# A change to a kernel

A Trainium2 kernel in raw Bass. Each change is traced through the code before it is run; then its result is given, and at the end why.

## The inputs

From the reference program:

~~~python
kernel_name = 'mk_macaron_d2_jaxref_r8_5c6e75'
~~~

The reference program's inputs, by name, type and shape:

~~~text
L0_attn_x: float32 [8, 512, 128]
L0_attn_A: float32 [32, 32]
L0_attn_Bm: float32 [32, 32]
L0_attn_C: float32 [128, 32]
L0_attn_D: float32 [128]
L0_attn_W_in: float32 [32, 128]
L0_attn_b_in: float32 [32]
L0_ffn_gate_w: float32 [8, 128]
L0_ffn_w1: float32 [8, 128, 512]
L0_ffn_b1: float32 [8, 512]
L0_ffn_w2: float32 [8, 512, 128]
L0_ffn_b2: float32 [8, 128]
L1_attn_w_qkv: float32 [128, 384]
L1_attn_w_out: float32 [128, 128]
L1_ffn_ln_gamma: float32 [128]
L1_ffn_ln_beta: float32 [128]
L1_ffn_mu: float32 [128, 16, 16]
L1_ffn_scale: float32 [1]
L1_ffn_w1: float32 [16, 128, 32]
L1_ffn_b1: float32 [16, 32]
L1_ffn_w2: float32 [16, 32, 128]
L1_ffn_b2: float32 [16, 128]
~~~

## The kernel

This version passes the check below. Parts that the changes do not touch are left out, as marked.

~~~python
from contextlib import ExitStack
import concourse.bass as bass
import numpy as np
from concourse import mybir
F32 = mybir.dt.float32
BF16 = mybir.dt.bfloat16
I32 = mybir.dt.int32
ALU = mybir.AluOpType
ACT = mybir.ActivationFunctionType
AX = mybir.AxisListType
P = 128
B, S, D = 8, 512, 128
T = B * S // P
TB = S // P
N = 32
# ... lines 16 to 23 left out
H, DH = 16, 8
Q_PART, K_PART = (0, 0, 1, 0, 2, 1), (0, 1, 0, 2, 0, 1)
STACK = DH * len(Q_PART)
E_AT = (0, 512, 1024, 896)
E_LEN = 1280
BIG = 1e30
MINUS_ONES = float(np.array([0xBF80BF80], np.uint32).view(np.float32)[0])
STACKS = 4
# ... lines 32 to 36 left out
R_COS, R_SIN, R_MQ, R_ALL = 0, S, 2 * S, 3 * S
# ... lines 38 to 67 left out
    def __init__(self, engine, sem, n=0):
        self.engine, self.sem, self.n = engine, sem, n
# ... lines 70 to 78 left out
def build(nc, a, consts, rotary, out, xhat_dram, yrow_dram, stages="fsf"):
    ctx = ExitStack()
    with ctx:
        def sb(name, shape, dt=F32):
            return ctx.enter_context(nc.sbuf_tensor(name, shape, dt))
        def sem(name):
            return ctx.enter_context(nc.semaphore(name))
        psum = ctx.enter_context(nc.psum_tensor("psum", [P, 8 * 512], F32))
        bank = [psum[:, 512 * i:512 * i + 512] for i in range(8)]
# ... lines 88 to 90 left out
        ident = cst[:, C_ID:C_ID + P]
# ... lines 92 to 98 left out
        xT = sb("xT", [P, 2, S])
        arena = sb("arena", [P, 2 * B * S])
        arena2 = sb("arena2", [P, 10752])
        arena3 = sb("arena3", [P, 2 * TB * E_LEN])
        arena4 = sb("arena4", [P, 8192])
        def carve(area, at, shape, dt=F32):
# ... lines 105 to 185 left out
        cos, sin = rot[:, R_COS:R_COS + S], rot[:, R_SIN:R_SIN + S]
        mask = rot[:, R_MQ:R_MQ + S]
        masked_scores = cst[:, C_EM:C_EM + S].bitcast(BF16).rearrange("p (i s) -> p i s", i=2)
        ident_bf = sb("ident_bf", [P, P], BF16)
        wqkv = sb("wqkv", [P, 3 * D])
        wqk = sb("wqk", [P, 2, P])
        wqk_turned = sb("wqk_turned", [P, 2, P])
        wout = sb("wout", [P, D])
        q_stack = [carve(arena, 2048 * i, (H // 2, S), BF16) for i in range(STACKS)]
        k_stack = [carve(arena2, 2048 * i, (H // 2, S), BF16) for i in range(STACKS)]
        prob_e = [carve(arena3, TB * E_LEN * i, (TB, E_LEN)) for i in range(2)]
        v_aug = [carve(arena4, 2048 * i, (TB, H, 32)) for i in range(2)]
        o_t = [carve(arena4, 4096 + 2048 * i, (TB, S)) for i in range(2)]
        raw = sb("raw", [P, 2, S])
        swapped = carve(arena2, 8192, (2, S))
        cut = sb("cut", [P, 2, 3, S], BF16)
# ... lines 202 to 204 left out
        m_rows = carve(arena2, 10240, (2, S), BF16)[0:3 * H // 2]
        o_den = sb("o_den", [P, H])
        o_tok = carve(arena2, 9216, (TB, D))
        o_hd = arena2[:, 9728:9728 + S]
        attw_in, att_w = sem("attw_in"), sem("att_w")
# ... lines 210 to 218 left out
        x_done = [sem(f"x_done{i}") for i in range(len(stages) + 1)]
# ... lines 220 to 276 left out
        def setup_vector(dve, chain):
# ... lines 278 to 283 left out
            if "f" in stages:
                dve.wait_ge(bias_in, 16)
                v, left = bsplit[:, 0, :], bsplit[:, 1, :]
                part = [bparts[:, r, :] for r in range(3)]
# ... lines 288 to 292 left out
        def scan_setup_scalar(act):
# ... lines 294 to 296 left out
            for j in range(NJ):
                rows = cols = slice(N * j, N * j + N)
# ... lines 299 to 347 left out
        GT = 8
        GROUPS = T // GT
# ... lines 350 to 375 left out
        def stats_root(act, n, g):
            if n == len(stages) or ("root", n, g) in taken:
                return
            taken.add(("root", n, g))
            c = slice(GT * g, GT * g + GT)
            act.wait_ge(var_sem, GROUPS * n + g + 1)
            nc.scalar.activation(st[:, 8, c], st[:, 7, c], ACT.Sqrt).then_inc(root_sem, 1)
# ... lines 383 to 392 left out
        def stats_after(dve, n, g):
            stats_take(dve, n, g)
            if g:
                stats_finish(dve, n, g - 1)
            if g == GROUPS - 1:
                stats_finish(dve, n, g)
# ... lines 399 to 408 left out
        def normalise_vector(dve, n, s, at, g, stored=None, stored_at=None):
# ... lines 410 to 419 left out
        def normalise_scalar(act, n, s, at, stored=None, stored_at=None):
            def tiles(g):
# ... lines 422 to 446 left out
        def ffn(n):
# ... lines 448 to 452 left out
            def sync(sp):
                rows = xhat_dram.rearrange("(t p) d -> p t d", p=P)
# ... lines 455 to 465 left out
            def vector(dve):
# ... lines 467 to 474 left out
                top, esum, prob, first, dest, lane, row = (r_t[:, k, :] for k in range(7))
# ... lines 476 to 491 left out
                cnt, tiles, tiles_to, cnt_to, r_a, r_b, off = (r_e[:, k, :] for k in range(7))
# ... lines 493 to 530 left out
                nc.vector.scalar_tensor_tensor(scatter_row[:], token, -1.0, pad, ALU.add, ALU.add).then_inc(s["rows_ready"], 1)
# ... lines 532 to 542 left out
                def result(j, k, used):
# ... lines 544 to 546 left out
                    nc.vector.tensor_copy(yg[:, k % 3, :], bank[6 + k % 2][:, 0:D]).then_inc(s["y_ready"], 1)
# ... lines 548 to 557 left out
                for g in range(GROUPS):
                    dve.wait_ge(back[g], at["back"][g] + 16)
                    for t in range(GT * g, GT * g + GT):
                        nc.vector.scalar_tensor_tensor(x[:, t, :], yback[:, t, :], prob[:, t:t + 1], x[:, t, :],
                                                       ALU.mult, ALU.add).then_inc(x_done[n + 1], 1)
                    stats_after(dve, n + 1, g)
            def scalar(act):
# ... lines 565 to 571 left out
                def tokens(j, k):
                    act.wait_ge(s["g_turned"], at["g_turned"] + j + 1)
                    nc.scalar.copy(xgT[:, k % 2, :], bank[k % 2][:, 0:P]).then_inc(s["xgT"], 1)
                def hidden(j, k):
                    act.wait_ge(s["h_mm"], at["h_mm"] + j + 1)
                    nc.scalar.copy(hid[:, k % 2, :], bank[2 + k % 2][:]).then_inc(s["h_out"], 1)
# ... lines 578 to 586 left out
            def tensor(pe):
                if n == stages.index("f"):
                    pe.wait_ge(placed_w, 1)
                for i in range(GROUPS):
                    for h in range(2):
                        for k in range(TB):
                            wait_normed(pe, s, at, GT * i + TB * h + k)
                            pe.transpose(bank[h][:, k * P:k * P + P], xh[:, 4 * h + k, :], ident).then_inc(s["turned"], 1)
# ... lines 595 to 622 left out
                def turn_in(j, k, have):
                    pe.wait_ge(gathered[k % AHEAD], at["gathered"][k % AHEAD] + have)
                    pe.transpose(bank[k % 2][:, 0:P], xg[:, k % AHEAD, :], ident).then_inc(s["g_turned"], 1)
# ... lines 626 to 682 left out
        def scan(n):
            s = {k: sem(f"s{n}_{k}") for k in (
# ... lines 685 to 687 left out
            def vector(dve):
                for g in range(2):
                    dve.wait_ge(s["ub_mm"], g + 1)
                    nc.vector.tensor_copy(half(state, g), bank[4 + g][:]).then_inc(s["level_done"], 1)
                for l in range(LEVELS):
                    for g in range(2):
                        dve.wait_ge(s["level_mm"], 2 * l + g + 1)
                        dve.wait_ge(s["level_done"], 2 * l + g + 1)
                        nc.vector.tensor_tensor(half(state, g), half(state, g), bank[6 + g][:], ALU.add).then_inc(s["level_done"], 1)
                for b in range(B):
                    dve.wait_ge(s["y_mm"], b + 1)
                    dve.wait_ge(s["d_added"], b + 1)
                    tiles = x[:, TB * b:TB * b + TB, :].rearrange("p t d -> p (t d)")
                    nc.vector.tensor_tensor(tiles, tiles, bank[4 + b % 4][:], ALU.add).then_inc(x_done[n + 1], TB)
                    if b % 2:
                        stats_after(dve, n + 1, b // 2)
            def half(v, g):
                return v[:, 4 * g:4 * g + 4, :].rearrange("p b c -> p (b c)")
            def gpsimd(pool):
                pool.wait_ge(scanw_in, 16 * (2 + 3 * NJ))
                for b in range(B):
                    wait_normed(pool, s, at, TB * b + TB - 1)
                    tiles = x[:, TB * b:TB * b + TB, :]
                    pool.tensor_tensor(tiles, tiles, d_rep[:].unsqueeze(1).to_broadcast([P, TB, D]), ALU.add).then_inc(s["d_added"], 1)
            def scalar(act):
                normalise_scalar(act, n, s, at)
                act.wait_ge(scanw_in, 16 * (2 + 3 * NJ))
                for g in range(2):
                    act.wait_ge(s["u_mm"], 4 * g + 4)
                    nc.scalar.activation(half(u1, g), bank[2 + g][:], ACT.Identity, bias=b_in[:, 0:1]).then_inc(s["u_kept"], 1)
            def tensor(pe):
                for g in range(2):
                    for i in range(2):
                        for h in range(2):
                            for k in range(TB):
                                wait_normed(pe, s, at, 16 * g + 8 * i + 4 * h + k)
                                pe.transpose(bank[h][:, k * P:k * P + P], xh[:, 4 * h + k, :], ident).then_inc(s["turned"], 1)
# ... lines 725 to 730 left out
                for g in range(2):
                    pe.wait_ge(s["u_kept"], g + 1)
                    pe.matmul(bank[4 + g][:], bm_diag[:], half(u1, g), start=True, stop=True).then_inc(s["ub_mm"], 1)
                for l in range(LEVELS):
                    step = 1 << l
                    for g in range(2):
                        pe.wait_ge(s["level_done"], 2 * l + g + 1)
                        to = bank[6 + g][:].rearrange("p (b c) -> p b c", b=4)
# ... lines 739 to 746 left out
                for b in range(B):
# ... lines 748 to 751 left out
                    if b >= 4:
                        pe.wait_ge(x_done[n + 1], TB * (b - 3))
# ... lines 754 to 761 left out
        mix_sems = {k: sem(f"m_{k}") for k in MIX_COUNTS}
        def mix(n):
            s, at = mix_sems, {k: v * stages[:n].count("m") for k, v in MIX_COUNTS.items()}
            def centre_vector(dve, g):
                dve.wait_ge(ready_sem, GROUPS * n + g + 1)
                for t in range(GT * g + BY_ACT, GT * g + GT):
                    nc.vector.tensor_scalar(xn[:, t, :], x[:, t, :], mean[:, t:t + 1], rstd[:, t:t + 1],
                                            ALU.subtract, ALU.mult).then_inc(s["centered_v"], 1)
            after_finish[n] = centre_vector
            def vector(dve):
# ... lines 772 to 775 left out
                for b in range(B):
                    dve.wait_ge(s["scaled"], at["scaled"] + b + 1)
                    tiles = xn[:, TB * b:TB * b + TB, :]
                    nc.vector.tensor_tensor(tiles, tiles, beta[:].unsqueeze(1).to_broadcast([P, TB, D]), ALU.add).then_inc(s["xn"], 1)
                norm, unit = st[:, 3, :], st[:, 4, :]
                for half in range(2):
                    c = slice(T // 2 * half, T // 2 * half + T // 2)
                    dve.wait_ge(s["norm_sqrt"], at["norm_sqrt"] + half + 1)
                    chain(nc.vector.tensor_scalar(norm[:, c], st[:, 2, c], 1e-12, None, ALU.max))
                    chain(nc.vector.reciprocal(unit[:, c], norm[:, c]))
                    nc.vector.tensor_scalar(unit[:, c], unit[:, c], mscale[:, 0:1], None, ALU.mult).then_inc(s["unit_ready"], 1)
# ... lines 787 to 802 left out
                def keep_in(b):
                    dve.wait_ge(s["in_mm"], at["in_mm"] + b + 1)
                    dve.wait_ge(s["weights"], at["weights"] + b + 1)
                    for j in range(2):
                        nc.vector.tensor_scalar(slot_in[:, j, :], bank[1][:, j * D:j * D + D], inv_d[:, bass.ds(b, 1), j:j + 1], None,
                                                ALU.mult).then_inc(s["in_kept"], 1)
# ... lines 809 to 816 left out
                step(0, 0)
                with dve.Fori(0, 3) as i:
                    step(2 * i + 1, 1)
                    step(2 * i + 2, 0)
                keep_c(7)
                keep_d(7, 1)
                keep_in(7)
# ... lines 824 to 829 stand in the diff
                        nc.vector.tensor_tensor(slot_out[:, h, 4 * j:4 * j + 4, :], bank[2 + 2 * h + j][:].rearrange("p (b d) -> p b d", b=4),
                                                mb2[:, h, :].unsqueeze(1).to_broadcast([P, 4, D]), ALU.add).then_inc(s["out_kept"], 1)
                for b in range(B):
                    dve.wait_ge(s["y_mm"], at["y_mm"] + b + 1)
                    for k in range(TB):
                        t = TB * b + k
                        nc.vector.scalar_tensor_tensor(x[:, t, :], bank[Y_BANK[b % 4]][:, k * D:k * D + D], inv_c[:, t:t + 1], x[:, t, :],
                                                       ALU.mult, ALU.add).then_inc(x_done[n + 1], 1)
                    if b % 2:
                        stats_after(dve, n + 1, b // 2)
            Y_BANK = (6, 0, 1, 4)
            def gpsimd(pool):
                pool.wait_ge(mixw_in, MIXW)
                for b in range(B):
# ... lines 844 to 848 left out
                    tiles = xn[:, TB * b:TB * b + TB, :]
                    pool.tensor_tensor(tiles, tiles, gamma[:].unsqueeze(1).to_broadcast([P, TB, D]), ALU.mult).then_inc(s["scaled"], 1)
                def units(b):
                    pool.wait_ge(s["unit_ready"], at["unit_ready"] + b // (B // 2) + 1)
                    h = b % 2
                    tiles = slice(TB * b, TB * b + TB)
                    if b >= 2:
                        pool.wait_ge(s["turned"], at["turned"] + TB * (b - 1))
                    pool.tensor_tensor(xh[:, TB * h:TB * h + TB, :], xn[:, tiles, :], st[:, 4, tiles].unsqueeze(2).to_broadcast([P, TB, D]),
                                       ALU.mult).then_inc(s["unit"], 1)
# ... lines 859 to 861 left out
            def scalar(act):
                def centre(g):
                    act.wait_ge(ready_sem, GROUPS * n + g + 1)
# ... lines 865 to 867 left out
                def squares(half):
# ... lines 869 to 874 left out
                    act.wait_ge(s["squared"], at["squared"] + T // 2 * half + T // 2)
                    c = slice(T // 2 * half, T // 2 * half + T // 2)
                    nc.scalar.activation(st[:, 2, c], st[:, 5, c], ACT.Sqrt).then_inc(s["norm_sqrt"], 1)
                def copy_xT(b, h):
                    act.wait_ge(s["turned"], at["turned"] + TB * b + TB)
                    nc.scalar.copy(xT[:, h, :], bank[0][:]).then_inc(s["xT_ready"], 1)
# ... lines 881 to 891 left out
                def keep_c(b):
                    act.wait_ge(s["turn_c0"], at["turn_c0"] + b + 1)
                    nc.scalar.copy(combT[:, 0, bass.ds(b, 1), :], bank[6][:]).then_inc(s["kept_c0"], 1)
                def keep_d(b, h):
                    act.wait_ge(s["turn_d0"], at["turn_d0"] + b + 1)
                    nc.scalar.copy(disp[:, h, 0:2, :].rearrange("p k s -> p (k s)"), bank[6][:]).then_inc(s["kept_d0"], 1)
                def keep_slots(b):
                    act.wait_ge(s["in_turned"], at["in_turned"] + b + 1)
                    nc.scalar.copy(slotT[:, :, bass.ds(b, 1), :], bank[1][:, SLOTS:].rearrange("p (e s) -> p e s", e=ME)).then_inc(s["slotT"], 1)
# ... lines 901 to 935 left out
            def tensor(pe):
# ... lines 937 to 940 left out
                def turn_tokens(b, h):
# ... lines 942 to 944 left out
                    for k in range(TB):
                        pe.transpose(bank[0][:, k * P:k * P + P], xh[:, TB * h + k, :], ident).then_inc(s["turned"], 1)
# ... lines 947 to 955 left out
                def logits_d(b, h):
                    if later(b):
                        pe.wait_ge(s["exp_d"], at["exp_d"] + 2 * b)
                    for j in range(2):
                        pe.matmul(bank[4 + j][:], mu[:, j * P:j * P + P], xT[:, h, :], start=True, stop=True).then_inc(s["logit_d"], 1)
# ... lines 961 to 1024 left out
                for h in range(2):
                    pe.wait_ge(s["h_gelu"], at["h_gelu"] + MG * (2 * h + 2))
                    for j in range(2):
                        for b in range(4 * j, 4 * j + 4):
                            for g in (2 * h, 2 * h + 1):
                                r = 64 * (g % 2)
                                last = pe.matmul(bank[2 + 2 * h + j][r:r + 64, (b % 4) * D:(b % 4) * D + D],
# ... lines 1032 to 1034 left out
                for b in range(B):
                    if b >= 4:
                        pe.wait_ge(x_done[n + 1], TB * (b - 3))
                    for k in range(TB):
                        for j in range(2):
                            last = pe.matmul(bank[Y_BANK[b % 4]][:, k * D:k * D + D], combT[:, j, b, k * P:k * P + P], slot_out[:, j, b, :],
                                             start=(j == 0), stop=(j == 1))
                    last.then_inc(s["y_mm"], 1)
            return dict(sync=lambda sp: None, vector=vector, scalar=scalar, tensor=tensor, gpsimd=gpsimd)
        def attention(n):
            s = {k: sem(f"a{n}_{k}") for k in (
                "normed misc_mm misc_read max_mm max_read exp_mm lower_mm "
# ... lines 1047 to 1070 stand in the diff
            for i in BODIES:
                for slot, step, b in JOBS[i]:
                    ORDER[step, b] = len(ORDER)
            def jobs_at(i, hh):
# ... lines 1075 to 1082 stand in the diff
            PAIRS = H // 2
            def max_head(hh):
# ... lines 1085 to 1098 stand in the diff
                            pe.wait_ge(s["normed"], TB * b + k + 1)
                            last = pe.transpose(to[:, k * P:k * P + P], xh[:, 4 * (b % 2) + k, :], ident)
                    elif step[0] in "ps":
                        w = wqk if step[0] == "p" else wqk_turned
                        last = pe.matmul(to[:], w[:, int(step[1]), :], xT[:, b % 2, :], start=True, stop=True)
                    elif step == "v":
                        for k in range(TB):
                            last = pe.matmul(to[:, k * P:k * P + P], xT[:, b % 2, k * P:k * P + P], wqkv[:, 2 * D:], start=True, stop=True)
                    elif step[0] == "m":
                        half = int(step[1])
                        pe.wait_ge(s["m_steps"], 4 * (2 * b + half + 1))
                        for k in range(TB):
                            last = pe.transpose(to[0:3 * HALF, :].bitcast(BF16)[:, k * P:k * P + P],
                                                m_cut[:, half, k].rearrange("p a c h -> p (a c h)"), ident_bf[:])
                    elif step[0] == "n":
# ... lines 1114 to 1124 left out
                def maxima(b, hh, unit, k, last):
                    number = 3 * (H * b + hh) + unit
                    to = bank[number % 2]
                    a, h = max_head(hh)
                    rows = slice(64 * a, 64 * a + STACK)
                    col = 3 * P if k == 0 else 0
                    if k == MAX_UNITS[unit][0] and number >= 2:
                        pe.wait_ge(s["max_read"], number - 1)
# ... lines 1133 to 1136 left out
                def exponents(b, hh, k, last):
                    a, h = exp_head(hh)
                    if k == 2:
                        number = N_UNITS * b + 3 * (hh // 2) + 2
                        to = bank[2 + 2 * (number % 2)][:, 2 * P * a:2 * P * a + 2 * P]
                        first = a == 0
                    else:
                        number = N_UNITS * b + 3 * (hh // 2) + hh % 2
                        b0 = 2 + 2 * (number % 2)
                        to = {0: bank[b0][:], 1: bank[b0 + 1][:, 0:3 * P], 3: bank[b0 + 1][:, 3 * P:]}[k]
                        first = k == 0
                    if first and number >= 2:
                        pe.wait_ge(s["prob"], number - 1)
                    if k == 2 and a == 1:
                        pe.wait_ge(s["lower_mm"], PAIRS * b + hh // 2 + 1)
                    rows = slice(64 * a, 64 * a + STACK + 3)
                    mm = pe.matmul(to, k_stack[b % STACKS][rows, h, k * P:k * P + P], q_stack[b % STACKS][rows, h, k * P:], start=True, stop=True)
                    if k == 2 and a == 0:
                        mm.then_inc(s["lower_mm"], 1)
                    if last:
                        mm.then_inc(s["exp_mm"], 1)
                def sums(b, g, blocks):
                    number = TB * b + g
                    if blocks[0] == 0:
                        pe.wait_ge(s["masked"], PAIRS * b + 2 * g + 2)
                        pe.wait_ge(s["values"], b + 1)
                        if number:
                            pe.wait_ge(s["sums_read"], number)
                    for k in blocks:
                        for j in range(4):
                            a, h = exp_head(4 * g + j)
                            last = pe.matmul(bank[6][32 * j:32 * j + 32, k * P:], v_aug[b % 2][:, k, HALF * a + h, :],
                                             prob_e[g % 2][:, j, E_AT[k]:E_AT[k] + S - k * P], start=(k == 0), stop=(k == TB - 1))
# ... lines 1170 to 1172 left out
                    found = group_of(i, hh)
                    if found and (hh % 4, turn) in SUM_AT:
                        sums(*found, SUM_AT[hh % 4, turn])
                    if turn == (1 if hh % 2 == 0 else 2):
                        for step, b, m in jobs_at(i, hh):
                            job(step, b, m)
                for i in BODIES:
                    if maxing(i):
# ... lines 1181 to 1223 stand in the diff
                    for unit, blocks in enumerate(MAX_UNITS):
                        number = 3 * (H * b + hh) + unit
                        frm = bank[number % 2]
                        dve.wait_ge(s["max_mm"], number + 1)
                        if number >= 2:
                            dve.wait_ge(s["max_read"], number - 1)
                        for k in blocks:
                            col = 3 * P if k == 0 else 0
                            n_keys = (k + 1) * P
                            last = nc.vector.tensor_tensor_reduce(masked_scores[:, number % 2, col:col + n_keys], frm[:, col:col + n_keys], mask[:, S - n_keys:],
                                                                  1.0, -3e38, ALU.add, ALU.max, row_max[:, b % 2, k, head:head + 1])
                        last.then_inc(s["max_read"], 1)
                        after_unit(unit)
                def cut_maxima(b, half, step):
                    m_steps = Chain(dve, s["m_steps"], 4 * (2 * b + half) + step)
                    v = row_max[:, b % 2].rearrange("p k (a h) -> p k a h", a=2)[:, :, :, QUARTER * half:QUARTER * half + QUARTER]
                    c = [m_cut[:, half, :, :, r, :] for r in range(3)]
                    if step == 0:
                        dve.wait_ge(s["max_read"], 3 * (H * b + HALF * half + HALF))
                        m_steps.mark(nc.vector.tensor_copy(c[0], v))
                    elif step == 1:
                        m_steps.sync()
                        m_steps.mark(nc.vector.tensor_tensor(m_left[:], v, c[0], ALU.subtract))
                    elif step == 2:
                        m_steps.sync()
                        m_steps.mark(nc.vector.tensor_copy(c[1], m_left[:]))
                    else:
                        m_steps.sync()
                        m_steps.mark(nc.vector.tensor_tensor(c[2], m_left[:], c[1], ALU.subtract))
                def job(step, b, m):
                    if step[0] == "s":
                        r = int(step[1])
# ... lines 1256 to 1268 stand in the diff
                                                o_den[:].rearrange("p (h a) -> p h a", a=2).unsqueeze(3).to_broadcast([P, HALF, 2, DH]),
                                                ALU.mult).then_inc(s["misc_read"], 1)
# ... lines 1271 to 1288 stand in the diff
                            elif hh == 0 and i:
                                cut_maxima(i - 1, 1, unit + 1)
                        if maxing(i):
                            row_maxima(i, hh, after_unit)
                            if hh % HALF == HALF - 1:
                                cut_maxima(i, hh // HALF, 0)
                        elif hh == 0 and maxing(i - 1):
                            for unit in range(3):
# ... lines 1297 to 1299 left out
                stats_after(dve, n + 1, GROUPS - 1)
            def scalar(act):
                def normalise(b):
                    if b >= 2:
                        act.wait_ge(s["misc_mm"], ORDER["xt", b - 2] + 1)
                    if b == 2:
                        act.wait_ge(ready_sem, GROUPS * n + GROUPS)
# ... lines 1307 to 1310 left out
                def exponentials(b, g, unit, hh):
                    number = N_UNITS * b + unit
                    act.wait_ge(s["exp_mm"], number + 1)
                    j = hh % 4
                    if unit % 3 < 2:
                        frm = psum_pair[number % 2]
                        to = prob_e[g % 2][:, j, 0:2 * S]
                    else:
                        frm = bank[2 + 2 * (number % 2)][:].rearrange("p (h c) -> p h c", h=2)
                        to = prob_e[g % 2][:, j - 1:j + 1, E_AT[2]:E_AT[2] + 2 * P]
                    nc.scalar.activation(to, frm, ACT.Exp, scale=DH ** -0.5).then_inc(s["prob"], 1)
# ... lines 1322 to 1351 stand in the diff
                normalise(0)
                normalise(1)
# ... lines 1354 to 1380 stand in the diff
                elif n:
# ... lines 1382 to 1393 stand in the diff
                def causal(b, pair):
                    pool.wait_ge(s["prob"], N_UNITS * b + 3 * pair + 3)
                    g, j = pair // 2, 2 * (pair % 2)
                    for head in (j, j + 1):
                        blocks = prob_e[g % 2][:, head, 0:E_AT[2] + P].rearrange("p (k c) -> p k c", c=P)[:, 0:9:4, :]
                        pool.affine_select(blocks, blocks, pattern=[[0, 3], [1, P]], compare_op=ALU.is_ge, fill=0.0,
                                           base=0, channel_multiplier=-1)
# ... lines 1401 to 1425 stand in the diff
                for op in range(first, last):
# ... lines 1427 to 1433 stand in the diff
                        if b:
                            engine.wait_ge(stack_in[m], STACK_DMAS * b)
                        issue.tensor_tensor(part[0], v, w, ALU.add).then_inc(turned_in[m], 1)
                    elif op == 2:
                        issue.tensor_tensor(v, v, w, ALU.add).then_inc(turned_in[m], 1)
                    elif op == 3:
                        issue.tensor_tensor(part[1], v, part[0], ALU.subtract).then_inc(turned_in[m], 1)
                    elif op == 4:
# ... lines 1442 to 1447 stand in the diff
                    sp.wait_ge(s["m_rows"], 2 * b + 1 + half)
# ... lines 1449 to 1479 stand in the diff
        block = ctx.enter_context(nc.Block())
        @block.sync
        def _(sp):
            load_sync(sp)
            for part in parts:
                part["sync"](sp)
            to = out.rearrange("b (k p) d -> p (b k) d", p=P)
            for g in range(GROUPS):
                sp.wait_ge(x_done[len(stages)], GT * g + GT)
                sp.dma_start(to[:, GT * g:GT * g + GT, :], x[:, GT * g:GT * g + GT, :]).then_inc(stored_out, 16)
            sp.wait_ge(stored_out, 16 * GROUPS)
        @block.scalar
        def _(act):
            load_scalar(act)
            for part in parts:
                part["scalar"](act)
        @block.vector
        def _(dve):
            for g in range(GROUPS):
                stats_after(dve, 0, g)
            setup_vector(dve, Chain(dve, sem("setup_v")))
# ... lines 1501 to 1513 left out
def kernel(**inputs):
# ... lines 1515 to 1522 left out
    xhat_dram = nc.dram_tensor("xhat_rows", (B * S, D), F32).ap()
# ... lines 1524 to 1526 left out
~~~

## The check

Each version is built for the chip and then run in the instruction-level simulator with its race detector on. The run must end, and the outputs must be finite and agree with the reference within bounds. A version can fail by a data race, a semaphore race, a deadlock, NaN or inf, wrong values, a read of memory that it has not written, or a refusal by the build. The simulator fills memory that was never written with NaN and refuses most reads of bytes that still belong to an earlier tile. The race detector takes semaphore waits and drains, with what follows from them, as order. Queue order serves between TensorE's matmuls and transposes, except in the row-tile case below; on another engine it does not order a compute instruction's write after an earlier compute instruction's read, whatever the distance. It also counts as data races, when nothing orders them, two engines on one PSUM bank and 32-partition quadrant, reads included; two matmuls from different row tiles of one tiling mode into one bank and quadrant; and two Pool instructions in which different Q7 cores both read or both write the same 16 partitions, the cores being counted from each operand's start partition. A wait on an engine's compute instruction covers its earlier compute instructions. Most reads of SBUF or PSUM bytes last written under another tensor's name are refused, padding included.

## Change 1, to the kernel above

~~~diff
--- before.py
+++ after.py
@@ -824,6 +824,17 @@
                 chain(nc.vector.reciprocal(inv_c[:], sum_c[:]))
                 chain(nc.vector.tensor_scalar(inv_c[:], inv_c[:], 0.5, None, ALU.mult))
                 chains["m"] = chain.n
+                if n + 1 == stages.index("a"):
+                    dve.wait_ge(attw_in, 48)
+                    nc.vector.tensor_copy(ident_bf[:], ident)
+                    for m in range(2):
+                        w = wqkv[:, m * D:m * D + D].rearrange("p (a h d) -> p a d h", a=2, d=DH)
+                        for half in range(2):
+                            nc.vector.tensor_copy(wqk[:, m, :].rearrange("p (a d h) -> p a d h", a=2, d=DH)[:, half], w[:, half])
+                            turned = wqk_turned[:, m, :].rearrange("p (a d h) -> p a d h", a=2, d=DH)[:, half]
+                            nc.vector.tensor_copy(turned[:, 0:DH // 2], w[:, half, DH // 2:])
+                            last = nc.vector.tensor_copy(turned[:, DH // 2:], w[:, half, 0:DH // 2])
+                    last.then_inc(att_w, 1)
                 for h in range(2):
                     for j in range(2):
                         dve.wait_ge(s["out_mm"], at["out_mm"] + 2 * h + j + 1)
@@ -1047,24 +1058,25 @@
                 "prob masked values sums_mm sums_read m_steps m_rows steps set_up".split())}
             turned_in = [sem(f"a{n}_turned_in{i}") for i in range(2)]
             sines = [sem(f"a{n}_sines{i}") for i in range(2)]
+            raw_in = [sem(f"a{n}_raw_in{i}") for i in range(2)]
             stack_in = [sem(f"a{n}_stack_in{i}") for i in range(2)]
             m_in = [sem(f"a{n}_m_in{i}") for i in range(2)]
             HALF, QUARTER = H // 2, H // 4
             BODIES = range(-1, B + 2)
             STACK_DMAS = 16 * 2 * len(Q_PART)
+            LAG = 12
             JOBS = {i: [] for i in BODIES}
             for b in range(B):
+                steps_in = ("xt", "p1", "s1", "p0", "s0") if b == 0 else ("xt", "p0", "s0", "p1", "s1")
                 if b < 2:
-                    at_body, at_slot = ((-1, -1, -1, -1, -1), (0, 1, 2, 3, 4)) if b == 0 else ((-1, 0, 0, 0, 0), (5, 0, 1, 2, 3))
+                    at_body, at_slot = ((-1,) * 5, (0, 1, 2, 3, 4)) if b == 0 else ((-1, 0, 0, 0, 0), (5, 0, 1, 2, 3))
                 else:
-                    at_body, at_slot = (b - 2,) * 5, (11, 12, 13, 14, 15)
-                for step, i, slot in zip(("xt", "p0", "s0", "p1", "s1"), at_body, at_slot):
+                    at_body, at_slot = (b - 2,) * 5, (10, 11, 12, 13, 14)
+                for step, i, slot in zip(steps_in, at_body, at_slot):
                     JOBS[i].append((slot, step, b))
-                JOBS[b] += [(4, "v", b), (9, "m0", b)]
-                JOBS[b + 1].append((2, "m1", b))
-                JOBS[b + 2] += [(5, "n0", b), (6, "n1", b), (7, "n2", b), (8, "n3", b), (10, "to", b)]
-                i, slot = (b + 2, 12) if b + 4 >= B else (b + 3, 0)
-                JOBS[i].append((slot, "wo", b))
+                JOBS[b] += [(6, "v", b), (9, "m0", b)]
+                JOBS[b + 1].append((1, "m1", b))
+                JOBS[b + 2] += [(2, "n0", b), (3, "n1", b), (4, "n2", b), (5, "n3", b), (7, "to", b), (8, "wo", b)]
             for i in BODIES:
                 JOBS[i].sort()
             ORDER = {}
@@ -1075,8 +1087,14 @@
                 return [(step, b, ORDER[step, b]) for slot, step, b in JOBS[i] if slot == hh]
             def maxing(i):
                 return 0 <= i < B
-            def exping(i):
-                return 1 <= i <= B
+            def exp_at(i, hh):
+                at = H * i + hh - LAG
+                return divmod(at, H) if 0 <= at < H * B else None
+            def misc_bank(m):
+                first_tail = ORDER["n0", B - 1]
+                if m < 6:
+                    return (7, 2, 3, 4, 5, 2)[m]
+                return bank_at_tail[m - first_tail] if m >= first_tail else 7
             SUM_AT = {(1, 2): (0,), (2, 1): (1,), (3, 1): (2, 3)}
             MAX_UNITS = ((3,), (2, 0), (1,))
             N_UNITS = H + H // 2
@@ -1085,14 +1103,19 @@
                 return 1 - hh % 2, hh // 2
             def exp_head(hh):
                 return hh % 2, hh // 2
+            bank_at_tail = (7, 0, 1, 2, 3, 4)
             def group_of(i, hh):
-                b, g = (i - 1, hh // 4 - 1) if hh >= 4 else (i - 2, 3)
-                return (b, g) if 0 <= b < B else None
+                at = (H * i + hh - LAG) // 4 - 1
+                return divmod(at, TB) if 0 <= at < TB * B else None
             def tensor(pe):
                 pe.wait_ge(att_w, 1)
                 def job(step, b, m):
-                    to = bank[7]
-                    if m:
+                    to = bank[misc_bank(m)]
+                    if 1 <= m < 5:
+                        pe.wait_ge(s["misc_read"], 1)
+                    elif m == ORDER["n1", B - 1]:
+                        pe.wait_ge(s["max_read"], 3 * H * B)
+                    elif m and not ORDER["n1", B - 1] < m < ORDER["to", B - 1]:
                         pe.wait_ge(s["misc_read"], m)
                     if step == "xt":
                         for k in range(TB):
@@ -1181,43 +1204,33 @@
                         for m in range(2):
                             pe.wait_ge(stack_in[m], STACK_DMAS * (i + 1))
                     for hh in range(H):
-                        mx, ex = maxing(i), exping(i)
-                        if ex and hh % HALF == 0:
-                            pe.wait_ge(m_in[hh // HALF], 32 * i)
+                        mx, ex = maxing(i), exp_at(i, hh)
                         if ex:
-                            exponents(i - 1, hh, 0, False)
+                            eb, eh = ex
+                            if eh % HALF == 0:
+                                pe.wait_ge(m_in[eh // HALF], 32 * (eb + 1))
+                            exponents(eb, eh, 0, False)
                         if mx:
                             maxima(i, hh, 0, 3, True)
                         if ex:
-                            exponents(i - 1, hh, 1, False)
+                            exponents(eb, eh, 1, False)
                         side(i, hh, 0)
                         if mx:
                             maxima(i, hh, 1, 2, False)
-                        if ex and hh % 2:
-                            exponents(i - 1, hh - 1, 2, False)
+                        if ex and eh % 2:
+                            exponents(eb, eh - 1, 2, False)
                         if ex:
-                            exponents(i - 1, hh, 3, True)
+                            exponents(eb, eh, 3, True)
                         if mx:
                             maxima(i, hh, 1, 0, True)
                         side(i, hh, 1)
                         if mx:
                             maxima(i, hh, 2, 1, True)
-                        if ex and hh % 2:
-                            exponents(i - 1, hh, 2, True)
+                        if ex and eh % 2:
+                            exponents(eb, eh, 2, True)
                         side(i, hh, 2)
             def vector(dve):
                 steps = Chain(dve, s["steps"])
-                if n == stages.index("a"):
-                    dve.wait_ge(attw_in, 48)
-                    nc.vector.tensor_copy(ident_bf[:], ident)
-                    for m in range(2):
-                        w = wqkv[:, m * D:m * D + D].rearrange("p (a h d) -> p a d h", a=2, d=DH)
-                        for half in range(2):
-                            nc.vector.tensor_copy(wqk[:, m, :].rearrange("p (a d h) -> p a d h", a=2, d=DH)[:, half], w[:, half])
-                            turned = wqk_turned[:, m, :].rearrange("p (a d h) -> p a d h", a=2, d=DH)[:, half]
-                            nc.vector.tensor_copy(turned[:, 0:DH // 2], w[:, half, DH // 2:])
-                            last = nc.vector.tensor_copy(turned[:, DH // 2:], w[:, half, 0:DH // 2])
-                    last.then_inc(att_w, 1)
                 def row_maxima(b, hh, after_unit):
                     a, h = max_head(hh)
                     head = HALF * a + h
@@ -1256,13 +1269,13 @@
                         dve.wait_ge(s["misc_mm"], m + 1)
                         if b:
                             dve.wait_ge(turned_in[r], 6 * b)
-                        nc.vector.tensor_tensor(swapped[:, r, :], bank[7][:], sin, ALU.mult).then_inc(sines[r], 1)
+                        nc.vector.tensor_tensor(swapped[:, r, :], bank[misc_bank(m)][:], sin, ALU.mult).then_inc(sines[r], 1)
                         dve.wait_ge(sines[r], b + 1)
                         dve.sem_inc(s["misc_read"], 1)
                     elif step[0] == "n":
                         k = int(step[1])
                         dve.wait_ge(s["misc_mm"], m + 1)
-                        got = bank[7][:].rearrange("p (g j c) -> p g j c", g=TB, c=32)
+                        got = bank[misc_bank(m)][:].rearrange("p (g j c) -> p g j c", g=TB, c=32)
                         steps(nc.vector.reciprocal(o_den[:], got[:, :, :, DH].rearrange("p g j -> p (g j)")))
                         to = o_tok[:, k, :].rearrange("p (a h c) -> p h a c", a=2, c=DH)
                         nc.vector.tensor_tensor(to, got[:, :, :, 0:DH].rearrange("p g (h a) c -> p (g h) a c", a=2),
@@ -1271,18 +1284,17 @@
                     elif step == "wo":
                         dve.wait_ge(s["misc_mm"], m + 1)
                         tiles = x[:, TB * b:TB * b + TB, :]
-                        nc.vector.tensor_tensor(tiles, tiles, bank[7][:].rearrange("p (k d) -> p k d", k=TB), ALU.add).then_inc(x_done[n + 1], TB)
+                        nc.vector.tensor_tensor(tiles, tiles, bank[misc_bank(m)][:].rearrange("p (k d) -> p k d", k=TB), ALU.add).then_inc(x_done[n + 1], TB)
                         dve.wait_ge(x_done[n + 1], TB * (b + 1))
                         dve.sem_inc(s["misc_read"], 1)
                 for step, b, m in [found for hh in range(H) for found in jobs_at(-1, hh)]:
                     job(step, b, m)
-                    if step == "s1":
-                        rotate(dve, nc.vector, 0, 0, 0, 6)
+                rotate(dve, nc.vector, 0, 0, 0, 6)
                 for i in BODIES[1:]:
-                    if i == B + 1:
-                        for g in range(GROUPS - 1):
-                            stats_after(dve, n + 1, g)
                     for hh in range(H):
+                        if (i, hh) == (B, 9):
+                            for g in range(GROUPS - 1):
+                                stats_after(dve, n + 1, g)
                         def after_unit(unit):
                             if hh == HALF:
                                 cut_maxima(i, 0, unit + 1)
@@ -1322,30 +1334,32 @@
                 def job(step, b, m):
                     if step == "xt":
                         act.wait_ge(s["misc_mm"], m + 1)
-                        nc.scalar.copy(xT[:, b % 2, :], bank[7][:]).then_inc(s["misc_read"], 1)
+                        nc.scalar.copy(xT[:, b % 2, :], bank[misc_bank(m)][:]).then_inc(s["misc_read"], 1)
                     elif step[0] == "p":
                         r = int(step[1])
                         act.wait_ge(s["misc_mm"], m + 1)
                         if b:
                             act.wait_ge(turned_in[r], 6 * b)
-                        nc.scalar.copy(raw[:, r, :], bank[7][:]).then_inc(s["misc_read"], 1)
+                        nc.scalar.copy(raw[:, r, :], bank[misc_bank(m)][:]).then_inc(raw_in[r], 1)
+                        act.wait_ge(raw_in[r], b + 1)
+                        act.sem_inc(s["misc_read"], 1)
                     elif step[0] == "m":
                         half = int(step[1])
                         act.wait_ge(s["misc_mm"], m + 1)
                         if b:
                             act.wait_ge(m_in[half], 32 * b)
-                        nc.scalar.copy(m_rows[:, half, :], bank[7][0:3 * HALF, :].bitcast(BF16)[:, 0:S]).then_inc(s["m_rows"], 1)
+                        nc.scalar.copy(m_rows[:, half, :], bank[misc_bank(m)][0:3 * HALF, :].bitcast(BF16)[:, 0:S]).then_inc(s["m_rows"], 1)
                         act.wait_ge(s["m_rows"], 2 * b + half + 1)
                         act.sem_inc(s["misc_read"], 1)
                     elif step == "v":
                         act.wait_ge(s["misc_mm"], m + 1)
                         act.wait_ge(s["set_up"], SET_UP)
-                        nc.scalar.copy(v_aug[b % 2][:, :, :, 0:DH], bank[7][:].rearrange("p (k h d) -> p k h d", k=TB, h=H)).then_inc(s["values"], 1)
+                        nc.scalar.copy(v_aug[b % 2][:, :, :, 0:DH], bank[misc_bank(m)][:].rearrange("p (k h d) -> p k h d", k=TB, h=H)).then_inc(s["values"], 1)
                         act.wait_ge(s["values"], b + 1)
                         act.sem_inc(s["misc_read"], 1)
                     elif step == "to":
                         act.wait_ge(s["misc_mm"], m + 1)
-                        nc.scalar.copy(o_hd[:], bank[7][:]).then_inc(s["misc_read"], 1)
+                        nc.scalar.copy(o_hd[:], bank[misc_bank(m)][:]).then_inc(s["misc_read"], 1)
                 stats_root(act, n, 0)
                 stats_root(act, n, 1)
                 act.wait_ge(ready_sem, GROUPS * n + 1)
@@ -1354,27 +1368,31 @@
                 for g in range(2, GROUPS):
                     stats_root(act, n, g)
                 for i in BODIES:
-                    if i == B + 1:
-                        for g in range(GROUPS - 1):
-                            stats_root(act, n + 1, g)
                     for hh in range(H):
-                        if hh == 9 and i >= 0 and i + 2 < B:
+                        if (i, hh) == (0, 0):
+                            for part in range(3):
+                                stack_part(act, 0, 1, part)
+                        if (i, hh) == (B, 12):
+                            for g in range(GROUPS - 1):
+                                stats_root(act, n + 1, g)
+                        if hh == 8 and i >= 0 and i + 2 < B:
                             normalise(i + 2)
-                        if exping(i):
-                            g = hh // 4
-                            group = TB * (i - 1) + g
-                            if hh % 4 == 0 and group >= 2:
+                        if exp_at(i, hh):
+                            eb, eh = exp_at(i, hh)
+                            g = eh // 4
+                            group = TB * eb + g
+                            if eh % 4 == 0 and group >= 2:
                                 act.wait_ge(s["sums_mm"], group - 1)
-                            exponentials(i - 1, g, 3 * (hh // 2) + hh % 2, hh)
-                            if hh % 2:
-                                exponentials(i - 1, g, 3 * (hh // 2) + 2, hh)
+                            exponentials(eb, g, 3 * (eh // 2) + eh % 2, eh)
+                            if eh % 2:
+                                exponentials(eb, g, 3 * (eh // 2) + 2, eh)
                         if hh % 4 == 3 and group_of(i, hh):
                             b, g = group_of(i, hh)
                             act.wait_ge(s["sums_mm"], TB * b + g + 1)
                             nc.scalar.copy(o_t[b % 2][:, g, :], bank[6][:]).then_inc(s["sums_read"], 1)
                         for step, b, m in jobs_at(i, hh):
                             job(step, b, m)
-            SET_UP = 8
+            SET_UP = 6
             def gpsimd(pool):
                 if n and stages[n - 1] == "m":
                     pool.wait_ge(mix_sems["h_mm"], MG * stages[:n].count("m"))
@@ -1382,12 +1400,8 @@
                     pool.wait_ge(x_done[n], T)
                 pool.wait_ge(zeroed, 2)
                 setup = Chain(pool, s["set_up"])
-                for first, many in ((0, 1), (1, STACKS - 1)):
-                    for rows in (slice(32, 64), slice(96, 128)):
-                        setup(pool.memset(arena2[rows, 2048 * first:2048 * (first + many)], MINUS_ONES))
-                    if first == 0:
-                        rotate(pool, pool, 0, 1, 0, 6)
-                        pool.wait_ge(turned_in[1], 6)
+                for rows in (slice(32, 64), slice(96, 128)):
+                    setup(pool.memset(arena2[rows, 0:2048 * STACKS], MINUS_ONES))
                 for i in range(2):
                     setup(pool.memset(v_aug[i][:], 0.0))
                     setup(pool.memset(v_aug[i][:, :, :, DH:DH + 1], 1.0))
@@ -1401,25 +1415,32 @@
                     short = prob_e[g % 2][:, j:j + 2, E_AT[3]:E_AT[3] + P]
                     pool.affine_select(short, short, pattern=[[0, 2], [1, P]], compare_op=ALU.is_ge, fill=0.0,
                                        base=0, channel_multiplier=-1).then_inc(s["masked"], 1)
+                rotate(pool, pool, 0, 1, 0, 6)
                 for m in range(2):
                     rotate(pool, pool, 1, m, 0, 6)
-                for i in BODIES[1:]:
-                    begun = 1 if i - 1 >= 0 and i + 1 < B else 0
-                    if begun:
+                for i in BODIES[1:B + 1]:
+                    keys_next = 1 if i >= 1 and i + 1 < B else 0
+                    if i:
+                        causal(i - 1, 1)
+                    if keys_next:
                         rotate(pool, pool, i + 1, 1, 0, 2)
-                    if i >= 2:
-                        causal(i - 2, PAIRS - 1)
-                    if begun:
-                        rotate(pool, pool, i + 1, 1, 2, 5)
-                    for pair in range(PAIRS - 1):
-                        if exping(i):
+                    if i:
+                        causal(i - 1, 2)
+                    if keys_next:
+                        rotate(pool, pool, i + 1, 1, 2, 4)
+                    if i:
+                        causal(i - 1, 3)
+                    if keys_next:
+                        rotate(pool, pool, i + 1, 1, 4, 6)
+                    if i:
+                        for pair in range(4, PAIRS):
                             causal(i - 1, pair)
-                        if pair == 0 and begun:
-                            rotate(pool, pool, i + 1, 1, 5, 6)
-                        if pair == PAIRS - 3 and i + 2 < B:
-                            rotate(pool, pool, i + 2, 0, 0, 3)
-                        if pair == PAIRS - 2 and i + 2 < B:
-                            rotate(pool, pool, i + 2, 0, 3, 6)
+                    if i + 2 < B:
+                        rotate(pool, pool, i + 2, 0, 0, 3)
+                    if i < B:
+                        causal(i, 0)
+                    if i + 2 < B:
+                        rotate(pool, pool, i + 2, 0, 3, 6)
             def rotate(engine, issue, b, m, first, last):
                 part = [cut[:, m, r, :] for r in range(3)]
                 v, w = raw[:, m, :], swapped[:, m, :]
@@ -1427,7 +1448,7 @@
                     if op:
                         engine.wait_ge(turned_in[m], 6 * b + op)
                     if op == 0:
-                        engine.wait_ge(s["misc_read"], ORDER[f"p{m}", b] + 1)
+                        engine.wait_ge(raw_in[m], b + 1)
                         issue.tensor_tensor(v, v, cos, ALU.mult).then_inc(turned_in[m], 1)
                     elif op == 1:
                         engine.wait_ge(sines[m], b + 1)
@@ -1442,6 +1463,17 @@
                         issue.tensor_tensor(v, v, part[0], ALU.subtract).then_inc(turned_in[m], 1)
                     else:
                         issue.tensor_tensor(part[2], v, part[1], ALU.subtract).then_inc(turned_in[m], 1)
+            PART_READY = (2, 4, 6)
+            def stack_part(engine, b, m, part):
+                engine.wait_ge(turned_in[m], 6 * b + PART_READY[part])
+                if part == 0 and b >= STACKS:
+                    engine.wait_ge(s["exp_mm"], N_UNITS * (b - STACKS + 1))
+                to, parts = ((q_stack, Q_PART), (k_stack, K_PART))[m]
+                for r in range(len(parts)):
+                    if parts[r] == part:
+                        for a in range(2):
+                            engine.dma_start(to[b % STACKS][64 * a + DH * r:64 * a + DH * r + DH, :, :],
+                                             cut[64 * a:64 * a + 64, m, part, :]).then_inc(stack_in[m], 16)
             def sync(sp):
                 sp.wait_ge(s["set_up"], 2)
                 def maximum(b, half):
@@ -1449,31 +1481,22 @@
                     for a in range(2):
                         sp.dma_start(q_stack[b % STACKS][64 * a + STACK:64 * a + STACK + 3, QUARTER * half:QUARTER * half + QUARTER, :],
                                      m_rows[3 * QUARTER * a:3 * QUARTER * a + 3 * QUARTER, half, :]).then_inc(m_in[half], 16)
-                def stack(b, m):
-                    sp.wait_ge(turned_in[m], 6 * (b + 1))
-                    if b == 1:
-                        sp.wait_ge(s["set_up"], 4)
-                    if b >= STACKS:
-                        sp.wait_ge(s["exp_mm"], N_UNITS * (b - STACKS + 1))
-                    to, part = ((q_stack, Q_PART), (k_stack, K_PART))[m]
-                    for r in range(len(Q_PART)):
-                        for a in range(2):
-                            sp.dma_start(to[b % STACKS][64 * a + DH * r:64 * a + DH * r + DH, :, :],
-                                         cut[64 * a:64 * a + 64, m, part[r], :]).then_inc(stack_in[m], 16)
+                for part in range(3):
+                    stack_part(sp, 0, 0, part)
                 for m in range(2):
-                    stack(0, m)
+                    for part in range(3):
+                        stack_part(sp, 1, m, part)
                 for i in BODIES[1:]:
-                    if i == 0:
-                        stack(1, 0)
-                        stack(1, 1)
                     if 1 <= i <= B:
                         maximum(i - 1, 1)
                     if i >= 1 and i + 1 < B:
-                        stack(i + 1, 1)
+                        for part in range(3):
+                            stack_part(sp, i + 1, 1, part)
                     if 0 <= i < B:
                         maximum(i, 0)
                     if i + 2 < B:
-                        stack(i + 2, 0)
+                        for part in range(3):
+                            stack_part(sp, i + 2, 0, part)
             return dict(sync=sync, vector=vector, scalar=scalar, tensor=tensor, gpsimd=gpsimd)
         kinds = {"f": ffn, "s": scan, "m": mix, "a": attention}
         parts = [kinds[k](n) for n, k in enumerate(stages)]
~~~

### Trace

1. Hunks in order.
 - Mix vector: the attention weight preparation (`ident_bf`, `wqk`, `wqk_turned`, `att_w`) moves in, before the `out_mm` loop.
 - Job tables: new semaphores `raw_in`, `LAG = 12`, new slots, and `p1, s1` before `p0, s0` for b = 0.
 - `exp_at`, `misc_bank` and `group_of`: exponents run 12 heads late, and side jobs use banks 7, 2, 3, 4, 5, 2, with `bank_at_tail` at the end.
 - Tensor: `misc_read` waits are relaxed for m = 1..4 and at the tail, and exponents use (eb, eh).
 - Vector: the preparation is removed, reads follow `misc_bank`, and stats move to body B, head 9.
 - Scalar: reads follow `misc_bank`, `raw_in` is added, and some stack DMAs issue from here. `SET_UP` goes 8 to 6.
 - Pool: one pair of memsets, `rotate(…0, 1…)` after them, and a new causal order.
 - `rotate` waits on `raw_in`; `stack_part` and sync deliver the stacks by part.

2. The moved preparation. It waits `attw_in` 48, which is the wait it had before. Destinations `ident_bf`, `wqk` and `wqk_turned` are tensors of their own, made with `sb`, not carved from an arena. The guard `n + 1 == stages.index("a")` needs a mix just before the first attention. The stages string is left out; the pool line `stages[n - 1] == "m"` shows that this layout is provided for. `last.then_inc(att_w, 1)` covers the earlier copies on Vector. The data is therefore ready for PE.
 The move also changes what `att_w` proves. Before, it was raised at the start of attention's vector part, after every mix read of PSUM. Now it is raised before the `out_mm` and `y_mm` loops. PE's `pe.wait_ge(att_w, 1)` no longer covers those reads.

3. ORDER by hand. Body -1: xt0 = 0, p1 = 1, s1 = 2, p0 = 3, s0 = 4, xt1 = 5. Body 0: p0 = 6, s0 = 7, p1 = 8, s1 = 9 (all b = 1), v0 = 10, m0 = 11, xt2 = 12. Banks: m=0 in 7, m=1 in 2, m=2 in 3, m=3 in 4, m=4 in 5, m=5 in 2, m=6 in 7. All three engines take `m` from the same table.

4. Can `misc_read` be met by different increments? m = 1..4 wait for 1, and only xt0's copy can give the first, since the other readers wait on `misc_mm` 2 or more. m = 5 waits for 5, which needs all five of xt0, p1, s1, p0 and s0. From m = 6 the jobs are serial again. No ambiguity there. Bank 2 at m = 5 is rewritten after that full count, so the Scalar read of p1 is ordered.

5. Do banks 2 to 5 still belong to mix when jobs 1 to 4 write them? Mix's vector reads `bank[2 + 2 * h + j]` (banks 2 to 5) for the slot outputs, then in the y loop it reads `bank[Y_BANK[b % 4]]` with `Y_BANK = (6, 0, 1, 4)`. Bank 4 is thus read at b = 3 and b = 7. Job m = 3 (p0 of b = 0) writes bank 4 from PE over 128 partitions and 512 columns.
 PE issues y of b = 7 after `pe.wait_ge(x_done[n + 1], TB * (b - 3))` = 16, which covers b = 3's read only. Nothing printed after it waits for b = 7's read, whose increments take `x_done` from 28 to 32.

6. Could the xt0 chain imply that read? xt0 waits `s["normed"]` for tiles 1 to 4. Scalar makes them in `normalise(0)`, after `stats_root` for groups 0 and 1 and `act.wait_ge(ready_sem, GROUPS * n + 1)`. GROUPS = 32 / 8 = 4. In mix, `stats_after` runs at b = 1, 3, 5 and 7 for g = 0, 1, 2 and 3. At b = 3, `stats_after(…, 1)` takes group 1 and finishes group 0. So `ready_sem` reaches 4n+1, and `var_sem` 4n+2, after b = 3. Only `if b == 2` waits for all four groups. Hence xt0, its Scalar copy and `misc_read` = 1 all depend on Vector no later than b = 3. Lines 1307 to 1310 and the middle of mix's scalar are left out; the explicit group 0 and 1 waits here and the later roots for groups 2 and 3 indicate that Scalar reaches this point early.

7. PE's path to p0 is then: y b = 7 into bank 4, transposes into bank 7, wait `misc_read` 1, p1 into bank 2, s1 into bank 3, p0 into bank 4. Vector meanwhile waits `y_mm` 8 and runs four `scalar_tensor_tensor` reads of bank 4. `att_w` is already 1, so it adds nothing. The jobs before p0 wait on no attention vector work: s1's read on Vector gates only m = 5. PE write and Vector read on the same bank and quadrants are unordered. The Trainium skill's PSUM page calls exactly this pair a collision, and here the overwrite would also lose y data. This is a real finding.

8. Banks 2, 3 and 5 are not y banks. The last vector reads there are `out_kept`, and y needs `slot_out`; PE lines 1032 to 1034, which may hold that wait, are left out. Bank 7 is not in `Y_BANK`. Maxima in banks 0 and 1 wait `stack_in`, which needs query rotation on Vector, queued after the mix reads and completed through `turned_in`. Those close.

9. Exponents. Body 0, head 12 gives at = 0, so (0, 0). It waits `m_in[0]` 32 and uses banks 2 and 3; number 1 uses 4 and 5. Body -1's side reads ended before m = 5 or m = 6 passed. The last is at = 127, at body 8, head 11. `group_of(8, 15)` gives 127 // 4 - 1 = 30, group (7, 2). `group_of(9, 3)` gives 131 // 4 - 1 = 31, group (7, 3). The sums therefore complete in the tail.

10. Tail jobs n0..n3, to and wo of b = 7 in body 9 use 7, 0, 1, 2, 3, 4. n1 waits `max_read` 384 for banks 0 and 1. Bank 2 at n3 follows Scalar's exponentials through the outputs it consumes; lines 1114 to 1124 are left out. `to` and `wo` wait `misc_read` m.

11. Set-up counts: two memsets plus two per `v_aug` is 2 + 4 = 6 = `SET_UP`. Sync waits 2, which covers the -1 rows of all stacks. Scalar's `stack_part(act, 0, 1, part)` first waits `turned_in[1]`, raised by Pool after those chained memsets. Parts are ready at 2, 4 and 6 steps. Closed.

12. Weighing: the bank 4 pair is unordered on every schedule by the printed waits, and nothing found earlier stops the run. Forecast: the race detector reports PE's p0 matmul into bank 4 against mix's last vector reads of bank 4.

Verdict before the run: it fails with a data race (chance of passing: 12 in 100).

### Result

The version deadlocked.

~~~text
DeadlockException: Deadlock detected!
simulate(): machine quiescent with 14 timeline(s) still parked — deadlock:
  The program has branches, so an instruction said to be still to come may never run.
  Core 0: PE is stuck at I-14039 (EventSemaphore, just before kernel.py:1191): a4_masked (Sem234) is 57 and must be >= 58. Everything found on this core that adds to it has run; PL I-8074 (TensorScalarAffineSelect, kernel.py:1416) is the last in program order.
  Core 0: ACT is stuck at I-1894 (EventSemaphore, just before kernel.py:1351): a4_misc_mm (Sem227) is 99 and 
~~~

## Trying a fix

PE's `a4_masked` wait of 58 is `PAIRS * b + 2 * g + 2` in `sums` for b = 7, g = 0, with PAIRS = 8. `group_of(8, 1)` selects that group. Pool has finished at 57. `BODIES` begins at -1, so change 1's `BODIES[1:B + 1]` yields only 0 to 7. Bodies 1 to 7 mask all eight pairs of batches 0 to 6, which is 56, and `causal(7, 0)` makes 57. Pairs 1 to 7 of batch 7 belong to body 8, which never comes. At head 1, turn 2, PE calls `sums` before job m1 of b = 7, number 99, so `misc_mm` stays 99; the ACT text is cut after that value. The repair must give Pool body 8. Extending the slice does so with the body's existing guards, whereas a lower wait would read unmasked probabilities.

~~~diff
--- before.py
+++ after.py
@@ -1419,5 +1419,5 @@
                 for m in range(2):
                     rotate(pool, pool, 1, m, 0, 6)
-                for i in BODIES[1:B + 1]:
+                for i in BODIES[1:B + 2]:
                     keys_next = 1 if i >= 1 and i + 1 < B else 0
                     if i:
~~~

Body 8 adds `causal(7, 1)` to `causal(7, 7)`, so `masked` reaches 64, the wait of the last `sums`. Its guards skip every rotation and `causal(8, 0)`. A race in bank 4 looks unlikely: Scalar runs `stats_root` for groups 2 and 3 before its xt0 copy, and the group 3 wait on `var_sem` likely covers mix's last reads. The tail jobs and their bank changes now run for the first time; left-out waits there are the main risk. Chance of passing: 77 in 100.

The patched version failed with a data race.

~~~text
RaceCondition: Single-core race (core 0)
WRITE(o_den) without proper synchronization with prior op READ(o_den) which is DVE instruction #2382, but this WRITE is only synchronized with DVE instructions through #2381.
Prior Instruction I-6628 : DVE TensorTensor wait:S[a4_steps]>=29 out=[dt.float32@arena2_set+9216:[[10752, 128], [8, 8], [64, 2], [1, 8]]] in=[dt.float32@psum_set+3584:[[4096, 128], [32, 16], [1, 8]], dt.float32@o_den_set:[[16, 128], [1, 16], [0, 8]]] op=AluOpType.mult  update:S[a4_misc_read]++1
Current Instruction I-6630 : DVE Reciprocal wait:S[a4_misc_mm]>=108 out=[dt.float32@o_den_set:[[16, 128], [1, 16]]] in=[dt.float32@psum_set+8:[[4096, 128], [32, 16]]]  update:S[a4_steps]++1
~~~

### A second try, on top of the first

The first fault is gone: Pool's missing body no longer stops the run, and a race that it hid now shows. #2382 is the multiply of n0 for b = 7: it waits `a4_steps` 29, which is 4 * 7 + 1, and reads `o_den`. The reciprocal waits `misc_mm` 108, so it is m = 107, n1, and writes `o_den`. Formerly PE waited `misc_read` m before each job, so that `misc_mm` carried the previous multiply's completion. Change 1 exempts n1, n2 and n3 of the last batch, and their banks differ while `o_den` is still single. Vector's queue does not order the write after the read. A wait on `misc_read` m in Vector's n branch supplies that order for all three; a PE wait would undo the overlap that the change sought.

~~~diff
--- before.py
+++ after.py
@@ -1276,4 +1276,5 @@
                         k = int(step[1])
                         dve.wait_ge(s["misc_mm"], m + 1)
+                        dve.wait_ge(s["misc_read"], m)
                         got = bank[misc_bank(m)][:].rearrange("p (g j c) -> p g j c", g=TB, c=32)
                         steps(nc.vector.reciprocal(o_den[:], got[:, :, :, DH].rearrange("p g j -> p (g j)")))
~~~

Jobs 0 to m - 1 each give one `misc_read`. For n1 this wait is 107, and the multiply of n0 supplies the last count; n2 and n3 follow alike. All counted work precedes job m, so no cycle arises, and for other n jobs PE already had that count. The tail's `to` and `wo` still wait on PE. What remains is banks 2 to 4 after the last exponentials, likely ordered by a left-out wait on the sums' copies, and the hand-over to the next stage. Chance of passing: 84 in 100.

The patched version passed the check.

The run confirms the loop bound and the `o_den` wait together; the patched version was not run on a chip. The patch cures both faults: the new wait orders only work that n1 to n3 of the last batch need, and other n jobs already had it through PE. PE's early issue is kept. "Bodies 1 to 7 mask all eight pairs of batches 0 to 6" is false: body 0 masks pair 0 of batch 0. Both forecasts guessed at left-out lines.

## Why change 1 failed

A wait for a count that nothing left can supply never ends; a chip would hang too, since the Trainium skill's page on debugging hangs lists unsatisfiable semaphore waits as a usual cause. Before the change, Pool's loop `for i in BODIES[1:]:` reached bodies 0 to 9.

The second rule is the check's: Vector's queue does not order a write after an earlier read. PE's wait before each job had protected the single scratch buffer.

The trace in hindsight. Step 1 passed over the Pool loop as "a new causal order", and step 11 counted only set-up. Step 9 concluded "The sums therefore complete in the tail" without counting `masked`.

Step 9 also miscounted: `group_of(8, 15)` has 131 // 4 - 1 = 31 and gives (7, 3), while (9, 3) has 135 // 4 - 1 = 32 and gives no group. Batch 7's groups all fall in body 8, which Pool skipped.

Steps 5 to 7 and 12 named a bank 4 race. The patched version keeps those lines and the check reported no race. Step 6 overlooked that `for g in range(2, GROUPS):` with `stats_root(act, n, g)` stands before Scalar's loop over `BODIES`, where xt0 is copied. Group 3's root waits for `var_sem` 4n + 4, which Vector likely raises after mix's last reads; the raising line is left out.

Step 4's "From m = 6 the jobs are serial again" is false for n1, n2 and n3 of batch 7 (m = 107 to 109), which skip PE's `misc_read` wait. Step 10 noted that n1 waits on `max_read`, but followed only the banks and not `o_den`. The first run ended before this race, and the first try's run reported it at n1. The added `dve.wait_ge(s["misc_read"], m)` restores the order there and at n2 and n3.

To carry over. When a software pipeline is lagged and a producer loop's bounds are rewritten, expand the slice into actual trips and compare the semaphore's final total with the consumer's last waits. Where a wait on a consumed count is dropped, look for scratch buffers such as `o_den` that it also ordered.
